# A change to a kernel

A Trainium2 kernel in raw Bass. Each change is traced through the code before it is run; then its result is given, and at the end why.

## The inputs

From the reference program:

~~~python
kernel_name = 'mk_decoder_preln_d1_seqx_r4_e81e9e'
~~~

The reference program's inputs, by name, type and shape:

~~~text
x: float32 [16, 256, 256]
ctx_1024: float32 [16, 256, 256]
L0_attn_W_qkv: float32 [16, 256, 48]
L0_attn_W_out: float32 [16, 16, 256]
L0_xattn_ifgate_w: float32 [16, 768]
L0_xattn_ifgate_b: float32 [16]
L0_xattn_outnorm_w: float32 [256]
L0_ffn_router_w: float32 [256, 8]
L0_ffn_router_b: float32 [8]
L0_ffn_expert_up: float32 [8, 1024, 256]
L0_ffn_expert_down: float32 [8, 256, 1024]
~~~

## The kernel

This version passes the check below. Parts that the changes do not touch are left out, as marked.

~~~python
import numpy as np
import concourse.bass as bass
from concourse import mybir
from contextlib import ExitStack
F32 = mybir.dt.float32
BF = mybir.dt.bfloat16
I32 = mybir.dt.int32
ALU = mybir.AluOpType
ACT = mybir.ActivationFunctionType
AX = mybir.AxisListType
B, S, D = 16, 256, 256
NT = B * 2
NH = 16
MH = 8
E = 8
TOK = B * S
NTILE = 71
REG = TOK + 128
XROWS = E * REG + (NTILE - TOK * 2 // 128) * 128
ROW = 260
NEG = -1.0e30
KF1 = 3
NQ = 3
LAG = 9
EARLY = 16
TBATCH = 9
ONES = float(np.array([0x3F803F80], np.uint32).view(np.float32)[0])
C_ID, C_MASK, C_U, C_SEL, C_M0, C_M1, C_TOK, C_EK, C_J, C_DUMP, C_RB, C_S0, C_IN, C_DN, C_END = (
    0, 128, 256, 384, 416, 417, 418, 450, 458, 529, 530, 538, 540, 544, 552)
class Signal:
    def __init__(self, sem, keys, step=1):
        self.sem = sem
        self.value = {k: step * (i + 1) for i, k in enumerate(keys)}
    def at(self, *key):
        return self.value.get(key, 0)
class Chain:
    def __init__(self, sem):
        self.sem, self.n = sem, 0
    def up(self):
        self.n += 1
        return 1
class Waits:
    def __init__(self, e):
        self.e, self.have = e, {}
    def wait_ge(self, sem, n):
        if n > self.have.get(id(sem), 0):
            self.have[id(sem)] = n
            self.e.wait_ge(sem, n)
def ok(b):
    return 0 <= b < B
# ... lines 51 to 207 left out
def of(steps, kind):
    return [s[1:] for s in steps if s[0] == kind]
def build(nc, x, ctx_in, ctx_t, wqkv, wout, wg, bg, gain, wr, br, wup, wdn, cst, out):
    xs = nc.dram_tensor("xs_scr", (XROWS, ROW), F32, kind="Internal").ap()
    osc = nc.dram_tensor("o_scr", (B, D * S), F32, kind="Internal").ap()
    qsc = nc.dram_tensor("q_scr", (B, 128, 2048), BF, kind="Internal").ap()
    gsc = nc.dram_tensor("g_scr", (9, 128, 256), BF, kind="Internal").ap()
    st = ExitStack()
    with st:
        def sb(name, shape, dt, c=st):
            return c.enter_context(nc.sbuf_tensor(name, shape, dt))
        def sem(name):
            return st.enter_context(nc.semaphore(name))
        def sig(name, keys, step=1):
            return Signal(sem(name), keys, step)
        pairs = [st.enter_context(nc.psum_tensor(f"pair{i}", [128, 2, 512], F32)) for i in range(4)]
        banks = [pairs[i // 2][:, i % 2, :] for i in range(8)]
        XB = sb("XB", [128, NT, ROW], F32)
        WU = sb("WU", [128, E * 4096], BF)
        CF = sb("CF", [128, C_END], F32)
# ... lines 228 to 234 left out
        WR = sb("WR", [128, 2, 8], F32)
        BG = sb("BG", [128, 24], F32)
        EM = sb("EM", [128, 2, 128], F32)
        GN = sb("GN", [128, 2], F32)
        dsel = sb("dsel", [128, 2, 32], F32)
        stat = sb("stat", [128, 2, 2, 6], F32)
        LS = sb("LS", [128, 4, 2, 5], F32)
        STG = sb("STG", [128, 2, 512], F32)
        idf = CF[:, C_ID:C_ID + 128]
# ... lines 244 to 246 left out
        def xb(b):
            return XB[:, 2 * b:2 * b + 2, 0:256]
# ... lines 249 to 251 left out
        RBie = sb("RBie", [128, EARLY], I32)
        t8ie = sb("t8ie", [128, E], I32)
        PMe = sb("PMe", [128, E], F32)
# ... lines 255 to 257 left out
        K = sb("K", [128, NQ, 2, 2, 256], F32, ca)
        Q = sb("Q", [128, NQ, 2, 256], F32, ca)
        Mp = sb("Mp", [128, 2, 2, 4, 32], BF, ca)
        MT = sb("MT", [128, 2, 256], BF, ca)
# ... lines 262 to 271 left out
        QN = sb("QN", [128, 2, 256], F32, ca)
        CnT = sb("CnT", [128, 2, 256], F32, ca)
        SPL = sb("SPL", [128, 2, 2048], BF, ca)
        Gq = sb("Gq", [128, 512], F32, ca)
        G = Gq[:, :].rearrange("p (k t c) -> p k t c", k=2, t=2)
# ... lines 277 to 280 left out
        MM = sb("MM", [64, 256], F32, ca)
# ... lines 282 to 285 left out
        PT = sb("PT", [128, 4, 2048], F32, ca)
        WQf = PT[:, 0, 0:1536].rearrange("p (k c) -> p k c", k=2)
        WO = OTs[:, 0:2, :]
# ... lines 289 to 293 left out
        LR = sb("LR", [128, 2, 3, 2, 256], BF, cl)
        CX = sb("CX", [128, 2, 2, 256], F32, cl)
        Q1 = sb("Q1", [128, 3072], BF, cl)
        cl.close()
        NX, NY, NF = 8, 3, NTILE - EARLY
        Hh = sb("Hh", [128, 2, 1024], BF)
        Hl = sb("Hl", [128, 2, 1024], BF)
        XTs = sb("XTs", [128, 2, 2, 2, 128], BF)
        yt = sb("yt", [128, 2, 256], F32)
        ix = sb("ix", [128, NX, 2], F32)
        TE = sb("TE", [128, NF], F32)
        TEi = sb("TEi", [128, NF], I32)
        RBi = sb("RBi", [128, NF], I32)
        RB = sb("RB", [128, NF], F32)
        t8 = sb("t8", [128, 8, E], F32)
        t8i = sb("t8i", [128, E], I32)
        cni = sb("cni", [128, E], I32)
        te8 = sb("te8", [128, 67, E], F32)[:, 0:NF, :]
        spare = sb("spare", [128, 168], F32)
        WD = sb("WD", [128, E * 4096], BF)
        WDO = [*range(5), *range(8, 32), *range(5, 8)]
        QS = (WD[:, 5120:8192], Q1[:, :])
        QB = [q[:, 0:2048].rearrange("p (a h k c) -> p a h k c", a=2, h=2, k=2) for q in QS]
        QC = [q[:, 2048:3072].rearrange("p (h k c) -> p h k c", h=2, k=2) for q in QS]
        cb = ExitStack()
        OB = sb("OB", [128, 512], F32)
# ... lines 320 to 322 left out
        hh = sb("hh", [128, 2, 256], F32)
        x3T = sb("x3T", [128, 2, 256], F32)
        SD = sb("SD", [128, 3, 4, 256], F32, cb)
        cb.close()
        XS = XB[:, 0:NX, :]
        Yf = XB[:, NX:NX + NY, 0:256]
        Hf = sb("Hf", [128, 2, 1024], F32)
        steps = list(attn_steps())
        bsteps = list(mlstm_steps())
        dvc, poc = Chain(sem("dve_chain")), Chain(sem("pool_chain"))
        l_c, l_w, l_wo, l_wg, l_z = sem("l_c"), (sem("l_w0"), sem("l_w1")), sem("l_wo"), sem("l_wg"), sem("l_z")
        l_x = [sem(f"l_x{i}") for i in range(4)]
        XPARTS = ((0, 2), (2, 4), (4, 16), (16, 32))
        def x_lane(b):
            return l_x[next(i for i, (t0, t1) in enumerate(XPARTS) if t0 <= 2 * b < t1)]
# ... lines 338 to 342 left out
        def chunk(c):
            dst, src, width = (WU, wup, 128) if c < 32 else (WD, wdn, 256)
            k = c if c < 32 else WDO[c - 32]
            v = dst[:, 1024 * k:1024 * k + 1024].rearrange("p (a h w) -> p a h w", h=2, w=width)
            return src[:, 512 * k:512 * k + 512], v[:, :, 0, :], v[:, :, 1, :], STG[:, c % 2, :].rearrange("p (a w) -> p a w", w=width)
        lns = [s[:2] for s in steps + bsteps if s[0] in ("A0s", "A6s", "B5s")]
        LNK = {k: i % 4 for i, k in enumerate(lns)}
# ... lines 350 to 379 left out
        def pair_of(*user):
            return pairs[place[user] % 4]
        def pair_free(w, *user):
            if place[user] >= 4:
                released(w, *users[place[user] - 4])
        def pair_left(w, k):
            released(w, *[u for i, u in enumerate(users) if i % 4 == k][-1])
# ... lines 387 to 416 left out
        def spl(b):
            return SPL[:, b % 2, :].rearrange("p (s h k c) -> p s h k c", s=2, h=2, k=2)
        def blk(n):
            return PT[:, n % 4, :]
        def high(t):
            return t.bitcast(BF).rearrange("p (c h) -> p c h", h=2)[:, :, 1]
# ... lines 423 to 429 left out
        UN = {u: i for i, u in enumerate(us)}
# ... lines 431 to 437 left out
        t_eb, t_ci, t_rb, l_ze = sem("t_eb"), sem("t_ci"), sem("t_rb"), sem("l_ze")
        tiles = [(j,) for j in range(NTILE)]
        halves = [(j, k) for j in range(NTILE) for k in range(2)]
        l_xs = [sem(f"l_xs{k}") for k in range(NX)]
        l_y = [sem(f"l_y{k}") for k in range(NY)]
        fT, fxh, fxl, fw, fdn, fy1, fy = (sig(n, tiles) for n in ("fT", "fxh", "fxl", "fw", "fdn", "fy1", "fy"))
        upm, gel, hhi, hlo = (sig(n, halves) for n in ("upm", "gel", "hhi", "hlo"))
        xtb, yb = banks[0], (banks[1], banks[4])
        parts = 8 * NTILE + LAG
        within = len(of(bsteps, "moe")) - 1
        def upb(j, k):
            return banks[2 + k] if j < EARLY or j % 2 == 0 else banks[5 + k]
        def upb_before(j):
            return j - 1 if j <= EARLY else j - 2
        def table(first, last, j):
            return first[:, j:j + 1] if j < EARLY else last[:, j - EARLY:j - EARLY + 1]
        def xs_at(j):
            return 16 * (j // NX + 1)
        def y_at(j):
            return 16 * (j // NY + 1)
        ZS, ZD = pairs[0], pairs[1]
        ob, den, tb = banks[4], banks[5], banks[6]
        sums = banks[7][:, 0:32].rearrange("p (t c) -> p t c", t=2)
        cnt = banks[7][:, 96:136]
        ISQ = float(1.0 / (32.0 ** 0.5))
# ... lines 463 to 484 left out
        def gate_rows(q):
            return slice(64 * q, 64 * q + 64)
        def lgp(b):
            c = 32 + 32 * (b // 2 % 2)
            return banks[7][:, c:c + 32]
        RV = CF[:, C_MASK + 64:C_MASK + 64 + 224].rearrange("p (k t c) -> p k t c", k=7, c=8)
        LG, PR, EQ, KY, O1, O2, TOT = (RV[:, k] for k in range(7))
        WV = WGf[:, :, :].rearrange("p a c -> p (a c)")
        MX, SM, KM, W2 = (WV[:, 32 + 4 * k:36 + 4 * k] for k in range(4))
        SS = WV[:, 48:56].rearrange("p (k t) -> p k t", k=2)
        CNT = WV[:, 56:64]
        MB = WV[:, 80:96].bitcast(BF)
        SLI = WV[:, 96:112].bitcast(I32).rearrange("p (r k t) -> p r k t", r=2, k=2)
        ek = CF[:, C_EK:C_EK + 8].rearrange("p (a c) -> p a c", a=1).broadcast_to([128, 4, E])
        def bt(v):
            return v.rearrange("p (t a) -> p t a", a=1).broadcast_to([128, 4, E])
# ... lines 501 to 650 left out
        def tensor_gates(e, w, kind, q, ps):
            if kind == "GT":
                w.wait_ge(g_act.sem, g_act.at("tanh", q))
                for k in range(2):
                    for tt in range(2):
                        t = e.transpose(ps[0:64, 256 * k + 128 * tt:256 * k + 128 * tt + 128], G[:, k, tt, gate_rows(q)], idf)
            else:
                w.wait_ge(g_act.sem, g_act.at("em", q))
                for tt in range(2):
                    t = e.transpose(ps[:, 64 * tt:64 * tt + 64], cs_[:, 128 * tt:128 * tt + 128], idf[0:64, 0:64])
            t.then_inc(g_pe.sem, 1)
# ... lines 662 to 675 left out
        def odd_to(b):
            return b if b % 2 else b - 1
        def heads(u):
            if u < 2:
                return ((u, 0, 0, 0, 256),)
            return ((0, 1, 0, 128, 128), (1, 1, 128, 128, 128))
# ... lines 682 to 808 left out
        def tensor_moe(e, w):
            def transposes(j):
                w.wait_ge(l_xs[j % NX], xs_at(j))
                w.wait_ge(fxl.sem, fxl.at(j - 1))
                for dk in range(2):
                    t = e.transpose(xtb[:, 256 * (j % 2) + 128 * dk:256 * (j % 2) + 128 * dk + 128], XS[:, j % NX, 128 * dk:128 * dk + 128], idf)
                t.then_inc(fT.sem, 1)
            reg = {}
            hands = [e.alloc_register(f"te{k}") for k in range(16)]
            def load8(j):
                if j % 8:
                    return {}
                w.wait_ge(t_eb if j < EARLY else t_rb, 1)
                n = min(8, NTILE - j)
                own = hands[j % 16:j % 16 + n]
                e.reg_load(own, TEie[0:1, j:j + n] if j < EARLY else TEi[0:1, j - EARLY:j - EARLY + n])
                return {j + k: e.snap(own[k], min_val=0, max_val=7) for k in range(n)}
            def part(g):
                if g < 0:
                    w.wait_ge(sd_.sem, sd_.at(B - 1, 2))
                    transposes(0)
                    w.wait_ge(w_lo, 64)
                    return
                j, fm = divmod(g, 8)
                if j < NTILE:
                    r = j % 2
                    if fm == 0:
                        w.wait_ge(fxl.sem, fxl.at(j))
                        reg.update(load8(j))
                    k = fm // 4
                    if fm % 4 == 0:
                        w.wait_ge(gel.sem, gel.at(upb_before(j), k))
                    n = 0
                    for dk in range(2):
                        for hw, hx in ((0, 0), (0, 1), (1, 0)):
                            off = 512 * fm + 256 * dk + 128 * hw
                            t = e.matmul(upb(j, k)[:, 128 * (fm % 4):128 * (fm % 4) + 128], WU[:, bass.ds(reg[j] * 4096 + off, 128)],
                                         XTs[:, r, hx, dk, :], start=n == 0, stop=n == 5)
                            n += 1
                    if fm % 4 == 3:
                        t.then_inc(upm.sem, 1)
                if g >= LAG:
                    i, fk = divmod(g - LAG, 8)
                    r = i % 2
                    w.wait_ge(hlo.sem, hlo.at(i, fk // 4))
                    if fk == 0:
                        w.wait_ge(ob_.sem, ob_.at(B - 1))
                        w.wait_ge(fy.sem, fy.at(i - 2))
                        w.wait_ge(fy1.sem, fy1.at(i - 2))
                    hsl = slice(128 * fk, 128 * fk + 128)
                    e.matmul(yb[r][:, 0:512], Hh[:, r, hsl], WD[:, bass.ds(reg[i] * 4096 + 512 * fk, 512)], start=fk == 0, stop=False,
                             skip_group_check=True)
                    t = e.matmul(yb[r][:, 0:256], Hl[:, r, hsl], WD[:, bass.ds(reg[i] * 4096 + 512 * fk, 256)], start=False, stop=fk == 7,
                                 skip_group_check=True)
                    if fk == 7:
                        t.then_inc(fdn.sem, 1)
                if fm == KF1 and j + 1 < NTILE:
                    transposes(j + 1)
            return part
        def ln_stats(e, w, kind, b):
# ... lines 869 to 875 left out
            for tt in range(2):
                e.bn_stats(stat[:, k % 2, tt, 0:6], src[:, tt, :]).then_inc(dvc.sem, dvc.up())
            w.wait_ge(dvc.sem, dvc.n)
            for tt in range(2):
                e.bn_aggr(mv[:, tt, 0:2], stat[:, k % 2, tt, 0:6]).then_inc(dvc.sem, dvc.up())
            w.wait_ge(dvc.sem, dvc.n)
            e.tensor_scalar(mv[:, :, 2], mv[:, :, 1], 1e-5, None, ALU.add).then_inc(var.sem, 1)
        def vector_setup(e, w):
            w.wait_ge(l_c, 16)
            e.tensor_copy(idb[:, :], idf)
            e.tensor_copy(mkb[:, :], CF[:, C_MASK:C_MASK + 128])
            e.tensor_copy(sel[:, :, :], CF[:, C_S0:C_S0 + 2].rearrange("p (a c) -> p a c", c=1).broadcast_to([128, 2, 128]))
            e.tensor_copy(Ub[:, :], CF[:, C_U:C_U + 128]).then_inc(cbf, 1)
        QKV = (slice(0, 512), slice(512, 768))
# ... lines 890 to 973 left out
        def vector_gate_sums(e, w, m, ps):
            w.wait_ge(gate.sem, gate.at(m))
            e.tensor_tensor(G[:, :, :, 8 * m:8 * m + 8], ps.rearrange("p (t k h) -> p k t h", t=2, k=2),
                            BG[:, 0:16].rearrange("p (k a h) -> p k a h", k=2, a=1).broadcast_to([128, 2, 2, 8]), ALU.add).then_inc(ga_.sem, 1)
# ... lines 978 to 990 left out
        def vector_gate_ends(e, w, q, ps):
            w.wait_ge(g_pe.sem, g_pe.at("emT", q))
            e.tensor_scalar(EM[:, :, gate_rows(q)], ps[:, 0:128].rearrange("p (t c) -> p t c", t=2), 5e-5, None, ALU.add).then_inc(g_dve.sem, 1)
# ... lines 994 to 1011 left out
            def link(t):
                t.then_inc(dvc.sem, dvc.up())
                w.wait_ge(dvc.sem, dvc.n)
# ... lines 1015 to 1111 left out
        def over(v, n):
            return v.rearrange("p (a c) -> p a c", a=1).broadcast_to([128, n, E])
        def tile_nos(j, n):
            return CF[:, C_J + j:C_J + j + n].rearrange("p (j a) -> p j a", a=1).broadcast_to([128, n, E])
        def vector_first(e, w, link):
# ... lines 1117 to 1131 left out
            e.tensor_copy(TEie[:, :], TEe[:, :])
            e.tensor_copy(RBie[:, :], RBe[:, :]).then_inc(t_eb, 1)
        def vector_tables(e, w, link, n):
            if n == 0:
                e.tensor_copy(cni[:, :], CNT).then_inc(t_ci, 1)
                link(e.tensor_tensor(t8[:, 1, :], CNT, CF[:, C_RB:C_RB + 8], ALU.subtract))
                e.tensor_copy(t8[:, 5, :], PMe[:, :])
                link(e.tensor_scalar(t8i[:, :], t8[:, 1, :], 63.5, 1.0 / 128.0, ALU.add, ALU.mult))
                e.tensor_copy(t8[:, 2, :], t8i[:, :])
                link(e.tensor_tensor(t8[:, 5, 1:8], PMe[:, 1:8], PMe[:, 0:7], ALU.subtract))
                e.tensor_scalar(t8[:, 6, :], t8[:, 5, :], -128.0, None, ALU.mult)
                link(e.tensor_tensor(t8[:, 2, :], t8[:, 2, :], t8[:, 5, :], ALU.subtract))
                e.scalar_tensor_tensor(t8[:, 6, 0:7], t8[:, 5, 1:8], 128.0, t8[:, 6, 0:7], ALU.mult, ALU.add)
            elif n == 1:
                e.tensor_tensor_scan(t8[:, 4, :], t8[:, 2, :], t8[:, 2, :], 0.0, ALU.add, ALU.max)
                link(e.tensor_scalar(t8[:, 3, :], t8[:, 2, :], -128.0, float(REG), ALU.mult, ALU.add))
                e.tensor_scalar(t8[:, 7, :], t8[:, 5, :], 128.0, None, ALU.mult)
                link(e.tensor_tensor(te8[:, :, :], over(t8[:, 4, :], NF), tile_nos(0, NF), ALU.is_le))
                e.tensor_tensor(t8[:, 3, :], t8[:, 3, :], t8[:, 6, :], ALU.add)
                link(e.tensor_reduce(TE[:, :], te8[:, :, :], AX.X, ALU.add))
                e.tensor_scalar(TE[:, :], TE[:, :], 7.0, None, ALU.min)
            else:
                link(e.tensor_tensor(te8[:, :, :], te8[:, :, :], over(t8[:, 3, :], NF), ALU.mult))
                e.tensor_copy(TEi[:, :], TE[:, :])
                link(e.tensor_reduce(RB[:, :], te8[:, :, :], AX.X, ALU.add))
                link(e.scalar_tensor_tensor(RB[:, :], CF[:, C_J:C_J + NF], 128.0, RB[:, :], ALU.mult, ALU.add))
                e.tensor_scalar(RBi[:, :], RB[:, :], t8[:, 7, 0:1], None, ALU.add).then_inc(t_rb, 1)
        def vector_moe(e, w):
            def low(j):
                r = j % 2
                w.wait_ge(fxh.sem, fxh.at(j))
                e.tensor_tensor(XTs[:, r, 1, :, :], xtb[:, 256 * r:256 * r + 256].rearrange("p (k c) -> p k c", k=2), XTs[:, r, 0, :, :],
                                ALU.subtract).then_inc(fxl.sem, 1)
            def part(g):
                if g < 0:
                    low(0)
                    return
                j, fm = divmod(g, 8)
                if j < NTILE and fm % 4 == 3:
                    r, k = j % 2, fm // 4
                    hs = slice(512 * k, 512 * k + 512)
                    w.wait_ge(gel.sem, gel.at(j, k))
                    w.wait_ge(fdn.sem, fdn.at(j - 2))
                    e.tensor_copy(Hh[:, r, hs], Hf[:, r, hs]).then_inc(hhi.sem, 1)
                    w.wait_ge(hhi.sem, hhi.at(j, k))
                    e.tensor_tensor(Hl[:, r, hs], Hf[:, r, hs], Hh[:, r, hs], ALU.subtract).then_inc(hlo.sem, 1)
                if g >= LAG and (g - LAG) % 8 == 7:
                    i = (g - LAG) // 8
                    r = i % 2
                    w.wait_ge(fy1.sem, fy1.at(i))
                    if i >= NY:
                        w.wait_ge(l_y[i % NY], y_at(i - NY))
                    e.scalar_tensor_tensor(Yf[:, i % NY, :], yb[r][:, 0:256], ix[:, i % NX, 1:2], yt[:, r, :], ALU.mult, ALU.add).then_inc(fy.sem, 1)
                if fm == KF1 and j + 1 < NTILE:
                    low(j + 1)
            return part
        def scaled(e, k, src, dst):
            for tt in range(2):
                t = e.activation(dst[:, tt, :], src[:, tt, :], ACT.Identity, bias=LS[:, k, tt, 4:5], scale=LS[:, k, tt, 3:4])
            return t
        def scalar_attn(e, w):
            for kind, b, P in steps:
                if kind == "weights" and b < 2:
                    w.wait_ge(l_w[b], 16)
                    e.activation(WQh[:, :, QKV[b]], WQf[:, :, QKV[b]], ACT.Copy).then_inc(wqh, 1)
                elif kind == "A0n":
                    w.wait_ge(rstd.sem, rstd.at("A0s", b))
# ... lines 1199 to 1265 left out
        def scalar_context(e, w, b):
            w.wait_ge(l_cx, 16 * (b + 1))
            w.wait_ge(l_sp[b % 2], 16 * (b // 2))
            w.wait_ge(gate.sem, gate.at(b - 2))
            e.activation(spl(b)[:, 1, 0, :, :], CnT[:, :, :], ACT.Copy).then_inc(ch_.sem, 1)
        def scalar_norm2(e, w, b):
            w.wait_ge(rstd.sem, rstd.at("A6s", b))
            w.wait_ge(qT.sem, qT.at(b - 1))
            scaled(e, LNK["A6s", b], xb(b), QN).then_inc(qn_.sem, 1)
        def scalar_queries(e, w, m, ps):
            w.wait_ge(qT.sem, qT.at(m))
            w.wait_ge(l_sp[m % 2], 16 * (m // 2))
            w.wait_ge(gate.sem, gate.at(m - 2))
            e.activation(spl(m)[:, 0, 0, :, :], ps.rearrange("p (k c) -> p k c", k=2), ACT.Copy).then_inc(qnh.sem, 1)
# ... lines 1280 to 1326 left out
        def scalar_moe(e, w):
            def high(j):
                r = j % 2
                w.wait_ge(fT.sem, fT.at(j))
                w.wait_ge(upm.sem, upm.at(j - 2, 1))
                e.activation(XTs[:, r, 0, :, :], xtb[:, 256 * r:256 * r + 256].rearrange("p (k c) -> p k c", k=2), ACT.Copy).then_inc(fxh.sem, 1)
            def part(g):
                if g < 0:
                    high(0)
                    return
                j, fm = divmod(g, 8)
                if j < NTILE and fm % 4 == 3:
                    r, k = j % 2, fm // 4
                    hs = slice(512 * k, 512 * k + 512)
                    w.wait_ge(upm.sem, upm.at(j, k))
                    w.wait_ge(hlo.sem, hlo.at(j - 2, k))
                    e.activation(Hf[:, r, hs], upb(j, k), ACT.Gelu).then_inc(gel.sem, 1)
                if g >= LAG and (g - LAG) % 8 == 7:
                    i = (g - LAG) // 8
                    r = i % 2
                    w.wait_ge(fdn.sem, fdn.at(i))
                    w.wait_ge(fw.sem, fw.at(i))
                    w.wait_ge(fy.sem, fy.at(i - 2))
                    e.activation(yt[:, r, :], yb[r][:, 256:512], ACT.Copy, scale=ix[:, i % NX, 1:2]).then_inc(fy1.sem, 1)
                if fm == KF1 and j + 1 < NTILE:
                    high(j + 1)
            return part
        def rstds(e, w, kind, b):
            mv = LS[:, LNK[kind, b], :, :]
            w.wait_ge(var.sem, var.at(kind, b))
            w.wait_ge(p_init.sem, p_init.at("half"))
            e.tensor_tensor(mv[:, :, 3], mv[:, :, 2], mhalf[:, 0:2], ALU.pow).then_inc(poc.sem, poc.up())
            w.wait_ge(poc.sem, poc.n)
            for tt in range(2):
                t = e.tensor_scalar(mv[:, tt, 4:5], mv[:, tt, 0:1], mv[:, tt, 3:4], -1.0, ALU.mult, ALU.mult)
            t.then_inc(rstd.sem, 1)
        def pool_split(e, w, c):
            _, hi, lo, s = chunk(c)
            w.wait_ge(l_st[c % 2], 16 * (c // 2 + 1))
            e.tensor_copy(hi, s).then_inc(poc.sem, poc.up())
            w.wait_ge(poc.sem, poc.n)
            e.tensor_tensor(lo, s, hi, ALU.subtract).then_inc(w_lo, 1)
        def gpsimd_attn(e, w):
            e.memset(mhalf[:, :], -0.5).then_inc(p_init.sem, 1)
            e.memset(Vp[:, :, :, :], 0.0).then_inc(poc.sem, poc.up())
            e.memset(Mp[:, :, :, :], 0.0).then_inc(p_init.sem, 1)
            w.wait_ge(poc.sem, poc.n)
# ... lines 1374 to 1379 left out
            def causal(v, n, done):
                dg = v.rearrange("p (g c) -> p g c", g=n)[:, :, 0:128]
                e.affine_select(out=dg, in_=dg, pattern=[[0, n], [1, 128]], compare_op=ALU.is_ge, fill=0.0, base=0,
                                channel_multiplier=-1).then_inc(done.sem, 1)
# ... lines 1384 to 1408 left out
        def pool_context(e, w, b):
            w.wait_ge(ch_.sem, ch_.at(b))
            e.tensor_tensor(spl(b)[:, 1, 1, :, :], CnT[:, :, :], spl(b)[:, 1, 0, :, :], ALU.subtract).then_inc(cl_.sem, 1)
        def gpsimd_mlstm(e, w, experts):
            for kind, b, u in bsteps:
                if kind == "split":
                    _, hi, lo, s = chunk(b)
                    w.wait_ge(w_hi, b - 31)
                    e.tensor_tensor(lo, s, hi, ALU.subtract).then_inc(w_lo, 1)
                elif kind == "B4p":
                    w.wait_ge(ms_.sem, ms_.at(b))
# ... lines 1420 to 1426 left out
                elif kind == "sc":
# ... lines 1428 to 1430 left out
                    e.indirect_dma_start(
                        out=xs, out_offset=bass.IndirectOffsetOnAxis(ap=SLI[:, m % 2, k, tt:tt + 1], axis=0), in_=XB[:, 4 * m + tt, :],
                        in_offset=None, bounds_check=XROWS - 1, oob_is_err=True).then_inc(l_sc[n % 4], 16)
                elif kind == "moe":
                    experts(b)
        def gpsimd_moe(e, w):
            def weights(j):
                q = j % NX
                w.wait_ge(t_eb if j < EARLY else t_rb, 1)
                w.wait_ge(l_xs[q], xs_at(j))
                w.wait_ge(fT.sem, fT.at(min(j, 1)))
                w.wait_ge(fy.sem, fy.at(j - NX))
                e.tensor_scalar(ix[:, q, 0:1], XS[:, q, 259:260], table(TEe, TE, j), XS[:, q, 258:259], ALU.is_equal, ALU.mult).then_inc(poc.sem, poc.up())
                w.wait_ge(poc.sem, poc.n)
                e.tensor_tensor(ix[:, q, 1:2], ix[:, q, 0:1], XS[:, q, 257:258], ALU.add).then_inc(fw.sem, 1)
            def part(g):
                if g < 0:
                    weights(0)
                    return
                j, fm = divmod(g, 8)
                if g >= LAG and (g - LAG) % 8 == 7:
                    i = (g - LAG) // 8
                    w.wait_ge(fy.sem, fy.at(i))
                    if i:
                        w.wait_ge(l_y[(i - 1) % NY], y_at(i - 1))
                    e.indirect_dma_start(
                        out=out, out_offset=bass.IndirectOffsetOnAxis(ap=XS[:, i % NX, 256:257].bitcast(I32), axis=0), in_=Yf[:, i % NY, :],
                        in_offset=None, bounds_check=TOK + 127, oob_is_err=True, compute_op=ALU.add).then_inc(l_y[i % NY], 16)
                if fm == KF1 and j + 1 < NTILE:
                    weights(j + 1)
            return part
        def load_chunk(e, w, c):
            src, _, _, _ = chunk(c)
            if c >= 2:
                w.wait_ge(w_lo, c - 1)
            e.dma_start(STG[:, c % 2, :], src).then_inc(l_st[c % 2], 16)
        def contexts_t(e, w, b):
            w.wait_ge(ch_.sem, ch_.at(b - 1))
            w.wait_ge(cl_.sem, cl_.at(b - 1))
            e.dma_start(CnT[:, :, :], ctx_t[b]).then_inc(l_cx, 16)
        def queries_out(e, w, m):
            w.wait_ge(cl_.sem, cl_.at(m))
            w.wait_ge(qnl.sem, qnl.at(m))
            e.dma_start(qsc[m], SPL[:, m % 2, :]).then_inc(l_sp[m % 2], 16)
        def sync_attn(e, w):
            def load_x(i):
                t0, t1 = XPARTS[i]
                e.dma_start(XB[:, t0:t1, 0:256], xv[:, t0:t1, :]).then_inc(l_x[i], 16)
            e.dma_start(CF[:, :], cst).then_inc(l_c, 16)
            load_x(0)
            e.dma_start(WQf[:, :, 0:512], wqkv[:, :, 0:512]).then_inc(l_w[0], 16)
# ... lines 1482 to 1524 left out
        def merged(e, w, b):
            w.wait_ge(l_o, 32 * (b + 1))
            w.wait_ge(mT.sem, mT.at(b - 2))
            e.dma_start(Mm[:, b % 2, :, :], osc[b, :].rearrange("(k p s) -> p k s", p=128, s=256)).then_inc(l_m[b % 2], 16)
        def gates_out(e, w, q):
            w.wait_ge(g_dve.sem, g_dve.at("pp", q))
            for k in range(2):
                e.dma_start(gsc[6 * k:6 * k + 3, gate_rows(q), :].rearrange("k p c -> p k c"), pp[:, 3 * k:3 * k + 3, :]).then_inc(l_g, 16)
        def contexts(e, w, b):
            w.wait_ge(t2m.sem, t2m.at(B - 1, 1))
            w.wait_ge(pvb.sem, pvb.at(b - 2, 2))
            e.dma_start(CX[:, b % 2, :, :], ctx_in[b].rearrange("(t p) d -> p t d", p=128)).then_inc(l_cb[b % 2], 16)
        def queries(e, w, b):
            r = b % 2
            w.wait_ge(s_.sem, s_.at(b - 2, 2))
            w.wait_ge(qb_z, min(b, 1) + 1)
            w.wait_ge(l_sp[r], 16 * (b // 2 + 1))
            e.dma_start(QC[r].rearrange("p h k c -> p (h k c)"), qsc[b, :, 1024:2048]).then_inc(l_q[r], 16)
            for j in range(4):
                e.dma_start(QB[r][32 * j:32 * j + 32, j % 2, :, :, :].rearrange("p h k c -> p (h k c)"),
                            qsc[b, 32 * j:32 * j + 32, 0:1024]).then_inc(l_q[r], 16)
        def decays(e, w, b):
            r = b % 2
            w.wait_ge(d_.sem, d_.at(b - 2, 2))
            w.wait_ge(lr_z, 1)
            w.wait_ge(l_on, 48)
            w.wait_ge(l_g, 32 * (b // 8 + 1))
            for j in range(4):
                hv = gsc[:, 8 * b:8 * b + 8, :].rearrange("q (k j) c -> q k j c", j=4)[:, :, j, :]
                e.dma_start(LR[32 * j:32 * j + 6, r, 0, :, :], hv[0:6]).then_inc(l_lr[r], 16)
                e.dma_start(LR[32 * j:32 * j + 6, r, 1 + j % 2, :, :], hv[3:9]).then_inc(l_lr[r], 16)
        def sync_mlstm(e, w):
# ... lines 1557 to 1587 left out
            for c in range(E):
                z = e.value_load(cni[0:1, c:c + 1], min_val=REG * c, max_val=REG * c + TOK)
                e.dma_start(xs[bass.ds(z, 128), :], xs[E * REG:E * REG + 128, :]).then_inc(l_ze, 16)
            for k in range(4):
                w.wait_ge(l_sc[k], 16 * 16)
            w.wait_ge(l_ze, 16 * E)
        def tile_rows(e, w, j):
            w.wait_ge(t_eb if j < EARLY else t_rb, 1)
            if j >= NX:
                w.wait_ge(l_y[(j - NX) % NY], y_at(j - NX))
            src = RBie[0:1, j:j + 1] if j < EARLY else RBi[0:1, j - EARLY:j - EARLY + 1]
            row = e.value_load(src, min_val=0, max_val=XROWS - 128)
            e.dma_start(XS[:, j % NX, :], xs[bass.ds(row, 128), :]).then_inc(l_xs[j % NX], 16)
        def sync_moe(e, w):
            for j in range(EARLY, NTILE):
                tile_rows(e, w, j)
            for j in range(NTILE - NY, NTILE):
                w.wait_ge(l_y[j % NY], y_at(j))
        with nc.Block() as block:
            @block.sync
            def _(e):
                w = Waits(e)
                sync_attn(e, w)
                sync_mlstm(e, w)
                sync_moe(e, w)
            @block.gpsimd
            def _(e):
                w = Waits(e)
                gpsimd_attn(e, w)
                experts = gpsimd_moe(e, w)
                gpsimd_mlstm(e, w, experts)
                for g in range(within, parts):
                    experts(g)
                for j in range(NTILE - NY, NTILE):
                    w.wait_ge(l_y[j % NY], y_at(j))
            @block.scalar
            def _(e):
                w = Waits(e)
                scalar_attn(e, w)
                experts = scalar_moe(e, w)
                scalar_mlstm(e, w, experts)
                for g in range(within, parts):
                    experts(g)
            @block.vector
            def _(e):
                w = Waits(e)
                vector_setup(e, w)
                vector_attn(e, w)
                experts = vector_moe(e, w)
                vector_mlstm(e, w, experts)
                for g in range(within, parts):
                    experts(g)
            @block.tensor
            def _(e):
                w = Waits(e)
                tensor_attn(e, w)
                experts = tensor_moe(e, w)
                tensor_mlstm(e, w, experts)
                for g in range(within, parts):
                    experts(g)
_INS = ["x", "ctx", "ctxt", "wqkv", "wout", "wg", "bg", "gain", "wr", "br", "wup", "wdn", "cst"]
def constants():
# ... lines 1650 to 1665 left out
    c[:, C_S0 + 1] = (p % 32 == 2) | (p % 32 == 3)
    c[:, C_TOK:C_TOK + 32] = 128 * np.arange(32)[None, :] + p[:, None]
    c[:, C_EK:C_EK + 8] = 8 - np.arange(8)
    c[:, C_J:C_J + NTILE] = np.arange(NTILE)
    c[:, C_DUMP] = TOK + p
    c[:, C_RB:C_RB + 8] = REG * np.arange(8)
    return c
# ... lines 1673 to 1687 left out
def kernel(**inputs):
    import concourse.bacc as _bacc
    from concourse import mybir as _mybir
    from concourse.bass_utils import run_bass_kernel_spmd as _run
    arrays = layout(inputs)
    nc = _bacc.Bacc("TRN2", target_bir_lowering=False, num_devices=1)
    args = [nc.dram_tensor(n + "_in", arrays[n].shape, F32, kind="ExternalInput").ap() for n in _INS]
    out = nc.dram_tensor("out_d", (TOK + 128, D), F32, kind="ExternalOutput").ap()
    build(nc, *args, out)
    r = _run(nc, [{n + "_in": arrays[n] for n in _INS}], core_ids=[0])
    return r.results[0]["out_d"][:TOK].reshape(B, S, D)
~~~

## The check

Each version is built for the chip and then run in the instruction-level simulator with its race detector on. The run must end, and the outputs must be finite and agree with the reference within bounds. A version can fail by a data race, a semaphore race, a deadlock, NaN or inf, wrong values, a read of memory that it has not written, or a refusal by the build. The simulator fills memory that was never written with NaN and refuses most reads of bytes that still belong to an earlier tile. The race detector takes semaphore waits and drains, with what follows from them, as order. Queue order serves between TensorE's matmuls and transposes, except in the row-tile case below; on another engine it does not order a compute instruction's write after an earlier compute instruction's read, whatever the distance. It also counts as data races, when nothing orders them, two engines on one PSUM bank and 32-partition quadrant, reads included; two matmuls from different row tiles of one tiling mode into one bank and quadrant; and two Pool instructions in which different Q7 cores both read or both write the same 16 partitions, the cores being counted from each operand's start partition. A wait on an engine's compute instruction covers its earlier compute instructions. Most reads of SBUF or PSUM bytes last written under another tensor's name are refused, padding included.

## Change 1, to the kernel above

~~~diff
--- before.py
+++ after.py
@@ -14,9 +14,10 @@
 MH = 8
 E = 8
 TOK = B * S
-NTILE = 71
+NTILE = 68
+PAIRS = range(56, 60)
 REG = TOK + 128
-XROWS = E * REG + (NTILE - TOK * 2 // 128) * 128
+XROWS = E * REG + 128
 ROW = 260
 NEG = -1.0e30
 KF1 = 3
@@ -25,8 +26,8 @@
 EARLY = 16
 TBATCH = 9
 ONES = float(np.array([0x3F803F80], np.uint32).view(np.float32)[0])
-C_ID, C_MASK, C_U, C_SEL, C_M0, C_M1, C_TOK, C_EK, C_J, C_DUMP, C_RB, C_S0, C_IN, C_DN, C_END = (
-    0, 128, 256, 384, 416, 417, 418, 450, 458, 529, 530, 538, 540, 544, 552)
+C_ID, C_MASK, C_U, C_SEL, C_M0, C_M1, C_TOK, C_EK, C_J, C_DUMP, C_RB, C_S0, C_IN, C_DN, C_POS, C_STEP, C_SIDE, C_END = (
+    0, 128, 256, 384, 416, 417, 418, 450, 458, 474, 475, 483, 485, 489, 497, 549, 565, 566)
 class Signal:
     def __init__(self, sem, keys, step=1):
         self.sem = sem
@@ -305,11 +306,12 @@
         TEi = sb("TEi", [128, NF], I32)
         RBi = sb("RBi", [128, NF], I32)
         RB = sb("RB", [128, NF], F32)
-        t8 = sb("t8", [128, 8, E], F32)
-        t8i = sb("t8i", [128, E], I32)
+        t8 = sb("t8", [128, 15, E], F32)
+        t8i = sb("t8i", [128, 2, E], I32)
+        TX = sb("TX", [128, 2, NF], F32)
+        PI = sb("PI", [128, len(PAIRS), 2], I32)
         cni = sb("cni", [128, E], I32)
-        te8 = sb("te8", [128, 67, E], F32)[:, 0:NF, :]
-        spare = sb("spare", [128, 168], F32)
+        spare = sb("spare", [128, 528], F32)
         WD = sb("WD", [128, E * 4096], BF)
         WDO = [*range(5), *range(8, 32), *range(5, 8)]
         QS = (WD[:, 5120:8192], Q1[:, :])
@@ -323,6 +325,7 @@
         hh = sb("hh", [128, 2, 256], F32)
         x3T = sb("x3T", [128, 2, 256], F32)
         SD = sb("SD", [128, 3, 4, 256], F32, cb)
+        te8 = SD[:, 2, :, :].rearrange("p a c -> p (a c)")[:, 0:NF * 2 * E].rearrange("p (j c) -> p j c", c=2 * E)
         cb.close()
         XS = XB[:, 0:NX, :]
         Yf = XB[:, NX:NX + NY, 0:256]
@@ -444,7 +447,14 @@
         upm, gel, hhi, hlo = (sig(n, halves) for n in ("upm", "gel", "hhi", "hlo"))
         xtb, yb = banks[0], (banks[1], banks[4])
         parts = 8 * NTILE + LAG
+        fyt = sig("fyt", [(j,) for j in PAIRS])
+        def turned(g):
+            return (g - LAG - 9) // 8 if g >= LAG and (g - LAG) % 8 == 1 else -1
         within = len(of(bsteps, "moe")) - 1
+        def rows_of(j):
+            if j not in PAIRS:
+                return ((0, 0, 128),)
+            return ((0, 0, 64), (1, 64, 64)) if j < PAIRS[-1] else ((0, 0, 64),)
         def upb(j, k):
             return banks[2 + k] if j < EARLY or j % 2 == 0 else banks[5 + k]
         def upb_before(j):
@@ -452,9 +462,9 @@
         def table(first, last, j):
             return first[:, j:j + 1] if j < EARLY else last[:, j - EARLY:j - EARLY + 1]
         def xs_at(j):
-            return 16 * (j // NX + 1)
+            return 16 * (j // NX + 1) + (16 if j >= PAIRS[0] and j % NX <= PAIRS[-1] % NX else 0)
         def y_at(j):
-            return 16 * (j // NY + 1)
+            return 16 * sum(len(rows_of(i)) for i in range(j % NY, j + 1, NY))
         ZS, ZD = pairs[0], pairs[1]
         ob, den, tb = banks[4], banks[5], banks[6]
         sums = banks[7][:, 0:32].rearrange("p (t c) -> p t c", t=2)
@@ -822,7 +832,14 @@
                 n = min(8, NTILE - j)
                 own = hands[j % 16:j % 16 + n]
                 e.reg_load(own, TEie[0:1, j:j + n] if j < EARLY else TEi[0:1, j - EARLY:j - EARLY + n])
-                return {j + k: e.snap(own[k], min_val=0, max_val=7) for k in range(n)}
+                found = {(j + k, 0): e.snap(own[k], min_val=0, max_val=7) for k in range(n)}
+                if j == PAIRS[0]:
+                    n = len(PAIRS)
+                    own_b = hands[(j + 8) % 16:(j + 8) % 16 + n]
+                    e.reg_load(own_b, TEi[64:65, j - EARLY:j - EARLY + n])
+                    found.update({(j + k, 1): e.snap(own_b[k], min_val=0, max_val=7) for k in range(n)})
+                    found.update({(j + k, 2 + h): e.snap(o[k], min_val=0, max_val=7) for h, o in enumerate((own, own_b)) for k in range(n)})
+                return found
             def part(g):
                 if g < 0:
                     w.wait_ge(sd_.sem, sd_.at(B - 1, 2))
@@ -838,13 +855,14 @@
                     k = fm // 4
                     if fm % 4 == 0:
                         w.wait_ge(gel.sem, gel.at(upb_before(j), k))
-                    n = 0
-                    for dk in range(2):
-                        for hw, hx in ((0, 0), (0, 1), (1, 0)):
-                            off = 512 * fm + 256 * dk + 128 * hw
-                            t = e.matmul(upb(j, k)[:, 128 * (fm % 4):128 * (fm % 4) + 128], WU[:, bass.ds(reg[j] * 4096 + off, 128)],
-                                         XTs[:, r, hx, dk, :], start=n == 0, stop=n == 5)
-                            n += 1
+                    for h, r0, nr in rows_of(j):
+                        n = 0
+                        for dk in range(2):
+                            for hw, hx in ((0, 0), (0, 1), (1, 0)):
+                                off = 512 * fm + 256 * dk + 128 * hw
+                                t = e.matmul(upb(j, k)[:, 128 * (fm % 4) + r0:128 * (fm % 4) + r0 + nr], WU[:, bass.ds(reg[j, h] * 4096 + off, 128)],
+                                             XTs[:, r, hx, dk, r0:r0 + nr], start=n == 0, stop=n == 5)
+                                n += 1
                     if fm % 4 == 3:
                         t.then_inc(upm.sem, 1)
                 if g >= LAG:
@@ -856,12 +874,29 @@
                         w.wait_ge(fy.sem, fy.at(i - 2))
                         w.wait_ge(fy1.sem, fy1.at(i - 2))
                     hsl = slice(128 * fk, 128 * fk + 128)
-                    e.matmul(yb[r][:, 0:512], Hh[:, r, hsl], WD[:, bass.ds(reg[i] * 4096 + 512 * fk, 512)], start=fk == 0, stop=False,
-                             skip_group_check=True)
-                    t = e.matmul(yb[r][:, 0:256], Hl[:, r, hsl], WD[:, bass.ds(reg[i] * 4096 + 512 * fk, 256)], start=False, stop=fk == 7,
+                    if i not in PAIRS:
+                        e.matmul(yb[r][:, 0:512], Hh[:, r, hsl], WD[:, bass.ds(reg[i, 0] * 4096 + 512 * fk, 512)], start=fk == 0, stop=False,
                                  skip_group_check=True)
+                        t = e.matmul(yb[r][:, 0:256], Hl[:, r, hsl], WD[:, bass.ds(reg[i, 0] * 4096 + 512 * fk, 256)], start=False, stop=fk == 7,
+                                     skip_group_check=True)
+                    else:
+                        for h, r0, nr in rows_of(i):
+                            for ob_c in range(2):
+                                n = 0
+                                for hw, hx in ((0, Hh), (0, Hl), (1, Hh)):
+                                    off = 512 * fk + 256 * hw + 128 * ob_c
+                                    t = e.matmul(yb[r][:, 128 * ob_c + r0:128 * ob_c + r0 + nr], WD[:, bass.ds(reg[i, 2 + h] * 4096 + off, 128)],
+                                                 hx[:, r, 128 * fk + r0:128 * fk + r0 + nr], start=fk == 0 and n == 0, stop=fk == 7 and n == 2,
+                                                 skip_group_check=True)
+                                    n += 1
                     if fk == 7:
                         t.then_inc(fdn.sem, 1)
+                i = turned(g)
+                if i in PAIRS:
+                    w.wait_ge(fy1.sem, fy1.at(i))
+                    for ob_c in range(2):
+                        t = e.transpose(yb[i % 2][:, 256 + 128 * ob_c:384 + 128 * ob_c], yt[:, i % 2, 128 * ob_c:128 * ob_c + 128], idf)
+                    t.then_inc(fyt.sem, 1)
                 if fm == KF1 and j + 1 < NTILE:
                     transposes(j + 1)
             return part
@@ -1132,30 +1167,48 @@
             e.tensor_copy(TEie[:, :], TEe[:, :])
             e.tensor_copy(RBie[:, :], RBe[:, :]).then_inc(t_eb, 1)
         def vector_tables(e, w, link, n):
+            flat = t8[:, :, :].rearrange("p k c -> p (k c)")
+            early, sizes, ends, bounds, nxt, held, step = (flat[:, 8 * a:8 * b] for a, b in ((1, 2), (2, 4), (4, 6), (6, 8), (8, 10), (10, 12), (12, 14)))
+            pairs_end, first_row = flat[:, 112:113], flat[:, 113:114]
+            place_ = CF[:, C_POS:C_POS + NF]
+            groups = place_.rearrange("p (j a) -> p j a", a=1).broadcast_to([128, NF, 2 * E])
+            def each_(v):
+                return v.rearrange("p (a c) -> p a c", a=1).broadcast_to([128, NF, 2 * E])
             if n == 0:
                 e.tensor_copy(cni[:, :], CNT).then_inc(t_ci, 1)
-                link(e.tensor_tensor(t8[:, 1, :], CNT, CF[:, C_RB:C_RB + 8], ALU.subtract))
-                e.tensor_copy(t8[:, 5, :], PMe[:, :])
-                link(e.tensor_scalar(t8i[:, :], t8[:, 1, :], 63.5, 1.0 / 128.0, ALU.add, ALU.mult))
-                e.tensor_copy(t8[:, 2, :], t8i[:, :])
-                link(e.tensor_tensor(t8[:, 5, 1:8], PMe[:, 1:8], PMe[:, 0:7], ALU.subtract))
-                e.tensor_scalar(t8[:, 6, :], t8[:, 5, :], -128.0, None, ALU.mult)
-                link(e.tensor_tensor(t8[:, 2, :], t8[:, 2, :], t8[:, 5, :], ALU.subtract))
-                e.scalar_tensor_tensor(t8[:, 6, 0:7], t8[:, 5, 1:8], 128.0, t8[:, 6, 0:7], ALU.mult, ALU.add)
+                e.tensor_copy(early[:, 0:1], PMe[:, 0:1])
+                e.tensor_copy(PI[:, :, :].rearrange("p k h -> p (k h)"), CF[:, C_SIDE:C_SIDE + 1].broadcast_to([128, 2 * len(PAIRS)]))
+                link(e.tensor_tensor(flat[:, 0:8], CNT, CF[:, C_RB:C_RB + 8], ALU.subtract))
+                e.tensor_scalar(t8i[:, 0, :], flat[:, 0:8], -0.5, 1.0 / 128.0, ALU.add, ALU.mult)
+                e.tensor_scalar(t8i[:, 1, :], flat[:, 0:8], 63.5, 1.0 / 128.0, ALU.add, ALU.mult)
+                link(e.tensor_tensor(early[:, 1:8], PMe[:, 1:8], PMe[:, 0:7], ALU.subtract))
+                link(e.tensor_copy(sizes, t8i[:, :, :].rearrange("p k c -> p (k c)")))
+                e.tensor_scalar(held[:, 0:8], sizes[:, 0:8], 128.0, None, ALU.mult)
+                e.tensor_scalar(held[:, 8:16], sizes[:, 0:8], 128.0, None, ALU.mult)
+                link(e.tensor_tensor(sizes[:, 8:16], sizes[:, 8:16], sizes[:, 0:8], ALU.subtract))
+                link(e.tensor_tensor(sizes[:, 0:8], sizes[:, 0:8], early, ALU.subtract))
             elif n == 1:
-                e.tensor_tensor_scan(t8[:, 4, :], t8[:, 2, :], t8[:, 2, :], 0.0, ALU.add, ALU.max)
-                link(e.tensor_scalar(t8[:, 3, :], t8[:, 2, :], -128.0, float(REG), ALU.mult, ALU.add))
-                e.tensor_scalar(t8[:, 7, :], t8[:, 5, :], 128.0, None, ALU.mult)
-                link(e.tensor_tensor(te8[:, :, :], over(t8[:, 4, :], NF), tile_nos(0, NF), ALU.is_le))
-                e.tensor_tensor(t8[:, 3, :], t8[:, 3, :], t8[:, 6, :], ALU.add)
-                link(e.tensor_reduce(TE[:, :], te8[:, :, :], AX.X, ALU.add))
-                e.tensor_scalar(TE[:, :], TE[:, :], 7.0, None, ALU.min)
+                e.tensor_tensor_scan(ends, sizes, sizes, 0.0, ALU.add, ALU.max)
+                e.tensor_scalar(nxt[:, 0:7], early[:, 1:8], 128.0, None, ALU.mult)
+                e.memset(nxt[:, 15:16], 0.0)
+                link(e.tensor_copy(nxt[:, 7:15], held[:, 0:8]))
+                e.tensor_tensor(step, nxt, held, ALU.subtract)
+                link(e.tensor_scalar(pairs_end, ends[:, 7:8], float(NTILE - len(PAIRS) - EARLY), None, ALU.max))
+                e.tensor_scalar(first_row, early[:, 0:1], 128.0, None, ALU.mult)
+                link(e.scalar_tensor_tensor(bounds, ends, pairs_end, ends, ALU.min, ALU.add))
+                e.tensor_tensor(step, step, CF[:, C_STEP:C_STEP + 16], ALU.add)
+                link(e.tensor_tensor(te8, each_(bounds), groups, ALU.is_le))
+                e.tensor_scalar(TX[:, 1, :], place_, bounds[:, 7:8], 64.0, ALU.min, ALU.mult)
+                link(e.tensor_reduce(TE[:, :], te8, AX.X, ALU.add))
             else:
-                link(e.tensor_tensor(te8[:, :, :], te8[:, :, :], over(t8[:, 3, :], NF), ALU.mult))
+                link(e.tensor_tensor(te8, te8, each_(step), ALU.mult))
+                e.tensor_scalar(TX[:, 0, :], TE[:, :], 8.0, -8.0, ALU.is_ge, ALU.mult)
+                link(e.tensor_reduce(RB[:, :], te8, AX.X, ALU.add))
+                e.tensor_tensor(TE[:, :], TE[:, :], TX[:, 0, :], ALU.add)
+                link(e.scalar_tensor_tensor(RB[:, :], RB[:, :], first_row, TX[:, 1, :], ALU.add, ALU.add))
+                link(e.tensor_scalar(TE[:, :], TE[:, :], 7.0, None, ALU.min))
                 e.tensor_copy(TEi[:, :], TE[:, :])
-                link(e.tensor_reduce(RB[:, :], te8[:, :, :], AX.X, ALU.add))
-                link(e.scalar_tensor_tensor(RB[:, :], CF[:, C_J:C_J + NF], 128.0, RB[:, :], ALU.mult, ALU.add))
-                e.tensor_scalar(RBi[:, :], RB[:, :], t8[:, 7, 0:1], None, ALU.add).then_inc(t_rb, 1)
+                e.tensor_copy(RBi[:, :], RB[:, :]).then_inc(t_rb, 1)
         def vector_moe(e, w):
             def low(j):
                 r = j % 2
@@ -1175,8 +1228,13 @@
                     e.tensor_copy(Hh[:, r, hs], Hf[:, r, hs]).then_inc(hhi.sem, 1)
                     w.wait_ge(hhi.sem, hhi.at(j, k))
                     e.tensor_tensor(Hl[:, r, hs], Hf[:, r, hs], Hh[:, r, hs], ALU.subtract).then_inc(hlo.sem, 1)
-                if g >= LAG and (g - LAG) % 8 == 7:
-                    i = (g - LAG) // 8
+                i = turned(g)
+                if i in PAIRS:
+                    w.wait_ge(fyt.sem, fyt.at(i))
+                    w.wait_ge(l_y[i % NY], y_at(i - NY))
+                    e.tensor_scalar(Yf[:, i % NY, :], yb[i % 2][:, 256:512], ix[:, i % NX, 1:2], None, ALU.mult).then_inc(fy.sem, 1)
+                i = (g - LAG) // 8
+                if g >= LAG and (g - LAG) % 8 == 7 and i not in PAIRS:
                     r = i % 2
                     w.wait_ge(fy1.sem, fy1.at(i))
                     if i >= NY:
@@ -1347,7 +1405,10 @@
                     w.wait_ge(fdn.sem, fdn.at(i))
                     w.wait_ge(fw.sem, fw.at(i))
                     w.wait_ge(fy.sem, fy.at(i - 2))
-                    e.activation(yt[:, r, :], yb[r][:, 256:512], ACT.Copy, scale=ix[:, i % NX, 1:2]).then_inc(fy1.sem, 1)
+                    if i not in PAIRS:
+                        e.activation(yt[:, r, :], yb[r][:, 256:512], ACT.Copy, scale=ix[:, i % NX, 1:2]).then_inc(fy1.sem, 1)
+                    else:
+                        e.activation(yt[:, r, :], yb[r][:, 0:256], ACT.Copy).then_inc(fy1.sem, 1)
                 if fm == KF1 and j + 1 < NTILE:
                     high(j + 1)
             return part
@@ -1434,6 +1495,8 @@
                 elif kind == "moe":
                     experts(b)
         def gpsimd_moe(e, w):
+            def row_nos(i, h):
+                return PI[:, i - PAIRS[0], h:h + 1] if i in PAIRS else XS[:, i % NX, 256:257].bitcast(I32)
             def weights(j):
                 q = j % NX
                 w.wait_ge(t_eb if j < EARLY else t_rb, 1)
@@ -1441,6 +1504,9 @@
                 w.wait_ge(fT.sem, fT.at(min(j, 1)))
                 w.wait_ge(fy.sem, fy.at(j - NX))
                 e.tensor_scalar(ix[:, q, 0:1], XS[:, q, 259:260], table(TEe, TE, j), XS[:, q, 258:259], ALU.is_equal, ALU.mult).then_inc(poc.sem, poc.up())
+                for h, r0, nr in rows_of(j) if j in PAIRS else ():
+                    w.wait_ge(poc.sem, poc.n)
+                    e.tensor_copy(PI[r0:r0 + nr, j - PAIRS[0], h:h + 1], XS[r0:r0 + nr, q, 256:257].bitcast(I32)).then_inc(poc.sem, poc.up())
                 w.wait_ge(poc.sem, poc.n)
                 e.tensor_tensor(ix[:, q, 1:2], ix[:, q, 0:1], XS[:, q, 257:258], ALU.add).then_inc(fw.sem, 1)
             def part(g):
@@ -1453,9 +1519,12 @@
                     w.wait_ge(fy.sem, fy.at(i))
                     if i:
                         w.wait_ge(l_y[(i - 1) % NY], y_at(i - 1))
-                    e.indirect_dma_start(
-                        out=out, out_offset=bass.IndirectOffsetOnAxis(ap=XS[:, i % NX, 256:257].bitcast(I32), axis=0), in_=Yf[:, i % NY, :],
-                        in_offset=None, bounds_check=TOK + 127, oob_is_err=True, compute_op=ALU.add).then_inc(l_y[i % NY], 16)
+                    for h, r0, nr in rows_of(i):
+                        if h:
+                            w.wait_ge(l_y[i % NY], y_at(i) - 16)
+                        e.indirect_dma_start(
+                            out=out, out_offset=bass.IndirectOffsetOnAxis(ap=row_nos(i, h), axis=0), in_=Yf[:, i % NY, :], in_offset=None,
+                            bounds_check=TOK + 127, oob_is_err=True, compute_op=ALU.add).then_inc(l_y[i % NY], 16)
                 if fm == KF1 and j + 1 < NTILE:
                     weights(j + 1)
             return part
@@ -1595,9 +1664,14 @@
             w.wait_ge(t_eb if j < EARLY else t_rb, 1)
             if j >= NX:
                 w.wait_ge(l_y[(j - NX) % NY], y_at(j - NX))
-            src = RBie[0:1, j:j + 1] if j < EARLY else RBi[0:1, j - EARLY:j - EARLY + 1]
-            row = e.value_load(src, min_val=0, max_val=XROWS - 128)
-            e.dma_start(XS[:, j % NX, :], xs[bass.ds(row, 128), :]).then_inc(l_xs[j % NX], 16)
+            if j not in PAIRS:
+                src = RBie[0:1, j:j + 1] if j < EARLY else RBi[0:1, j - EARLY:j - EARLY + 1]
+                row = e.value_load(src, min_val=0, max_val=XROWS - 128)
+                e.dma_start(XS[:, j % NX, :], xs[bass.ds(row, 128), :]).then_inc(l_xs[j % NX], 16)
+                return
+            for p in (0, 64):
+                row = e.value_load(RBi[p:p + 1, j - EARLY:j - EARLY + 1], min_val=0, max_val=XROWS - 128)
+                e.dma_start(XS[p:p + 64, j % NX, :], xs[bass.ds(row, 64), :]).then_inc(l_xs[j % NX], 16)
         def sync_moe(e, w):
             for j in range(EARLY, NTILE):
                 tile_rows(e, w, j)
@@ -1666,7 +1740,14 @@
     c[:, C_S0 + 1] = (p % 32 == 2) | (p % 32 == 3)
     c[:, C_TOK:C_TOK + 32] = 128 * np.arange(32)[None, :] + p[:, None]
     c[:, C_EK:C_EK + 8] = 8 - np.arange(8)
-    c[:, C_J:C_J + NTILE] = np.arange(NTILE)
+    c[:, C_J:C_J + EARLY] = np.arange(EARLY)
+    full = [j for j in range(EARLY, NTILE) if j not in PAIRS]
+    for n, j in enumerate(full + list(PAIRS)):
+        c[:, C_POS + j - EARLY] = 2 * n
+        c[64:, C_POS + j - EARLY] += j in PAIRS
+    c[:, C_STEP:C_STEP + 16] = REG
+    c[:, C_STEP + 7] = -7 * REG
+    c[:, C_SIDE] = TOK + 64 + p % 64
     c[:, C_DUMP] = TOK + p
     c[:, C_RB:C_RB + 8] = REG * np.arange(8)
     return c
~~~

### Trace

1. Hunks in order.
- Constants: NTILE 71→68, PAIRS 56..59, XROWS = E*REG+128; C_J is cut to 16 columns, and C_POS (52), C_STEP (16), C_SIDE (1) are added.
- SBUF: `t8`, `t8i`, `TX`, `PI`, `spare` resized or new; `te8` becomes a view of `SD[:, 2]`.
- Signals: `fyt`, `turned`, `rows_of`, `xs_at`, `y_at`.
- TensorE: `load8` returns keyed handles; up-projection by halves; a transposed down-projection for pairs in `yb`; transposes back.
- VectorE: new `vector_tables`; a `fy` branch for pairs.
- ScalarE: a copy of `yb[r][:, 0:256]` for pairs.
- Pool: `PI` copies, two scatters per pair. Sync: two 64-row loads per pair. Host constants follow.

2. Space and the `te8` view. NF = 52, so 52*16 = 832 floats fit the 1024 of `SD[:, 2]`. `SD` is 12 KiB, and `Hf`, allocated after `cb.close()`, is 8 KiB; `SD[:, 2]` starts 8 KiB in, so `Hf` at that base ends where the view begins. The growth of `t8`, `t8i`, `TX`, `PI` and `spare` (224+32+416+32+1440 bytes) equals the 2144 bytes of the old `te8`. The last earlier reads of `SD[:, 2]` and their ordering before `te8` are in left-out lines.

3. Do the tables give right rows? `t8i[0]` rounds (cnt-0.5)/128, so remainders 65..127 round up; `t8i[1]` is the ceiling. Their difference marks remainders 1..64 as halves. `ends` is cumulative, `pairs_end = max(ends[7], 48)`, and `bounds = min(ends, pairs_end) + ends`, in 64-row units.
Capacity: 64 full slots less 16 early is units 0..95; pair units 96..102 make seven. With 63 full and 8 halves, one half takes a spare full slot and seven remain. With 67 full and 1 half, units 96..101 go to full tiles and 102 to the half. Both fit.
Rows: at an end of full tiles the step is REG + 128*early(e+1) - held(e); at c=7 it is held(0) - held(7) - 7*REG; for halves the term `min(place_, bounds[:, 7:8])*64` has stopped growing, so held(e+1)-held(e)+REG is right. The last step reaches E*REG, whose 128 rows exist.

4. Vector order in the tables. Each reader is behind a `link`: `sizes` is read after `link(e.tensor_copy(sizes...))`; `step += C_STEP` comes after the `pairs_end` link covers `step = nxt - held`; TE's addition of `TX[:, 0]` comes after the RB reduction's link; TEi is copied after the linked minimum. A wait covers that engine's earlier instructions, and the flat ranges 8..114 lie inside 120. This holds.

5. Semaphore totals. `xs_at(56)` = 16*8+16 = 144: seven earlier loads plus two of 16 give 9*16. `xs_at(64)` = 160, and `xs_at(60)` = 128 with no extra. `y_at` sums one or two scatters per tile of a slot; tile 59 has one. The second scatter waits for `y_at(i) - 16`, the first one's completion. The counts agree.

6. Scatter indices. For h=0, partitions 0..63 carry row numbers and 64..127 carry TOK+64+p%64 from `C_SIDE`. Padding in a half numbers from TOK upward and stays below TOK+64, so indices within one DMA are unique, as the Trainium skill's DMA page requires for accumulating scatters. VectorE's fill of `PI` precedes `t_rb`, which Pool waits for. The `PI` copies start at partition 0 or 64, with `w.wait_ge(poc.sem, poc.n)` before each and after the last, so Q7 cores are ordered.

7. Can the new turn-back loop hang? Tile 56: ScalarE raises `fy1` at g = 9+448+7 = 464; TensorE and VectorE act at g = 466, since `turned(466)` = (466-18)//8 = 56. Pool waits for `fy` at its g = 464, and VectorE needs only `l_y` of tile 53 there. TensorE's next use of that bank, tile 58 at g = 473, waits for `fy.at(56)`. For tile 59 `turned` is at 490, inside parts = 553. No cycle shows.

8. Registers. At j=56 `own = hands[8:16]` and `own_b = hands[0:4]`, which held tiles 48..51; the down-projection then stands at (448-9)//8 = 54, held in `hands[6]`, so nothing live is overwritten. The register cost of repeated `snap` calls is not printed.

9. Up-projection by halves. Each (fm, h) group runs six matmuls, start at n=0 and stop at n=5, before the next group begins in that bank. A later start clears bits, but the finished groups are never added to again. Their data stay. Correct.

10. Does the same hold for the pair down-projection? The lines are `for h...: for ob_c in range(2):` with `start=fk == 0 and n == 0`, all into `yb[r]`, one 2 KiB bank, all 128 partitions. The four groups cover columns 0..63 (h0, ob0), 128..191 (h0, ob1), 64..127 (h1, ob0) and 192..255 (h1, ob1), and each stays open over fk = 0..7.
Tile 56, fk=0: (h0, ob0) starts, then adds n=1 and n=2. (h0, ob1) then issues a matmul with start. By the Trainium skill's PSUM page that clears the written bits of the whole bank in all four quadrants, not only its 64 columns. So columns 0..63 keep their data with clear bits. (h1, ob0) and (h1, ob1) start too; after fk=0 only columns 192..255 have bits set.
fk=1: (h0, ob0), n=0 has start False and finds clear bits, so it overwrites columns 0..63 and the fk=0 sum is lost. The same befalls columns 128..191 and 64..127. From n=1 on bits are set and fk=1..7 accumulate. The middle trip fk=4 adds properly, and fk=7 ends with seven eighths of the hidden sum in three of four groups.
Tile 59 with one half has two groups; ob0 loses fk=0 there.

11. Is this hidden by anything? `skip_group_check=True` removes the group check. The non-pair branch starts once over columns 0..511 and only adds afterwards, so it escapes. No memset seeds the bank, and the skill says such a mistake raises no error.

12. Do real rows reach pair tiles? The sum of ceilings over experts exceeds 64 unless all eight counts are multiples of 128, and 64 full slots exist; some halves or full tiles then land at units 96 and up. Their rows have nonzero weights in `ix[:, :, 1:2]`, and one eighth of the 1024 hidden units missing from half or more of their output features is far beyond rounding.

13. Remaining reads. Transposing `yt` per 128-column block into `yb` columns 256..511 gives rows by features, and `fyt` orders the VectorE read. In tile 59 the unwritten columns hold finite values of earlier tiles and go to dump rows.

14. Weighing: waits, indices and tables hold where printed. The certain fault, on every schedule, is the four interleaved accumulation groups with separate starts in one bank. The run should finish with finite outputs that disagree for tokens served by tiles 56..59. The unseen register cost and the left-out `SD` ordering are lesser risks. Forecast: wrong values.

Verdict before the run: it gives wrong values (chance of passing: 7 in 100).

### Result

The version failed with a data race.

~~~text
RaceCondition: Serialization hazard (Pool instruction with Q7 core 4 reading SBUF partitions 64-79 then Pool instruction with Q7 core 0 reading SBUF partitions 64-79): the earlier instruction completes at semaphore $226 >= 288 and engine Pool has only waited for $226 >= 272 when the current instruction issues; two Q7 cores both reading, or both writing, the same 16 SBUF partitions at the same time can corrupt data and hang the Pool engine (seen on trn2 hardware). Make the Pool engine wait for the earlier instruction's completion before it issues the current one.
Earlier instruction:
I-3372 :  PL DMACopy out=[dt.float32@out_d_set:[[256, 4224], [1, 256]]] in=[dt.float32@XB_set+2600:[[8320, 128], [1, 256]], dt.int32@XB_set+1556:[[8320, 128], [1, 1]], R[Pool_val_4223_3370]] queue=qPoolDynamic mode=Copy oob_is_err=True cce_op=AluOpType.add single_packet=False ant_dge_precooked=False  update:S[l_y2]+=16
Current instruction:
I-3378 :  PL TensorCopy wait:S[pool_chain]>=140 out=[dt.int32@PI_set+513:[[8, 64], [1, 1]]] in=[dt.int32@XB_set+532736:[[8320, 64], [1, 1]]]  update:S[pool_chain]++1
~~~

## Trying a fix

The offset 1556 = 5*260+256 and Yf offset 2600 = 10*260 identify the earlier instruction as tile 53's scatter on `l_y2`, complete at 18*16 = 288. Pool issues it at g = 440, having waited only for tile 50's 272. At g = 443 `weights(56)` runs the added `e.tensor_copy(PI[r0:r0 + nr, ...])`; for h=1 its operand starts at partition 64, so core 0 reads partitions 64-79, which core 4 reads for the scatter. The `poc` waits order compute only. The newest scatter before `weights(j)` is always j-3, and older ones are already awaited, so waiting for `y_at(j - NY)` before each h=1 copy covers tiles 56 to 58. Separately, step 10's fault stands: repeated starts in one `yb` bank clear the other groups' bits, so only the bank's first matmul may start.

~~~diff
--- before.py
+++ after.py
@@ -887,5 +887,5 @@
                                     off = 512 * fk + 256 * hw + 128 * ob_c
                                     t = e.matmul(yb[r][:, 128 * ob_c + r0:128 * ob_c + r0 + nr], WD[:, bass.ds(reg[i, 2 + h] * 4096 + off, 128)],
-                                                 hx[:, r, 128 * fk + r0:128 * fk + r0 + nr], start=fk == 0 and n == 0, stop=fk == 7 and n == 2,
+                                                 hx[:, r, 128 * fk + r0:128 * fk + r0 + nr], start=fk == 0 and h + ob_c + n == 0, stop=fk == 7 and n == 2,
                                                  skip_group_check=True)
                                     n += 1
@@ -1506,4 +1506,6 @@
                 e.tensor_scalar(ix[:, q, 0:1], XS[:, q, 259:260], table(TEe, TE, j), XS[:, q, 258:259], ALU.is_equal, ALU.mult).then_inc(poc.sem, poc.up())
                 for h, r0, nr in rows_of(j) if j in PAIRS else ():
+                    if h:
+                        w.wait_ge(l_y[j % NY], y_at(j - NY))
                     w.wait_ge(poc.sem, poc.n)
                     e.tensor_copy(PI[r0:r0 + nr, j - PAIRS[0], h:h + 1], XS[r0:r0 + nr, q, 256:257].bitcast(I32)).then_inc(poc.sem, poc.up())
~~~

Pool waits only for a scatter it has already issued, so no deadlock cycle arises, and the `poc` waits order the shifted copy before later Pool instructions. With one start per tile, the first write of each other column group meets clear bits and overwrites, then accumulates; the groups' columns are disjoint. The residual risks are a table or row error in the pair tiles, or a race later than tile 56 that this stop hid. Passing is more likely than not. Chance of passing: 77 in 100.

The patched version passed the check.

The run confirms the patch as a whole, though not on a chip. The `l_y` wait cures the race. It gives up the overlap of each h=1 copy with the scatter of tile j-3, whose completion Pool would await anyway before its next scatter. No run tested the start edit alone: it follows the bank-wide clearing rule, but the runs do not show that this check would have refused the repeated starts.

## Why change 1 failed

The check's rule for Pool decides it: two Q7 cores must not both read, or both write, the same 16 partitions together, cores being counted from each operand's start partition. The Trainium skill's GPSIMD page adds that consecutive Pool instructions do not synchronise the cores. Before the change, the printed compute instructions and scatters of `gpsimd_moe` all began at partition 0, so each core kept its own rows. A chip could be harmed too: the message reports corruption and hangs on hardware.

The trace in hindsight. Step 6 went wrong. It said the `PI` copies "start at partition 0 or 64", then "so Q7 cores are ordered", having checked only the `poc` waits. It took the neighbours for compute instructions and never compared the preceding `e.indirect_dma_start(`, which ends in `.then_inc(l_y[i % NY], 16)`. Step 14's "waits, indices and tables hold" repeats the error.

Step 10's bank argument follows the PSUM page, but step 14 called it "the certain fault" and forecast wrong values from it. The first run stopped at the race, and the patched version has a single start per tile, so neither run tests that forecast for this check. By that page a chip would lose the fk=0 sums of every group but the last in each pair tile; not run.

To carry over. When a Pool compute instruction is added whose operands start at another partition than those of the Pool instructions around it, map its Q7 cores against Pool DMAs still in flight as well as Pool compute. Where different cores both read or both write the same 16 partitions, look for a wait or a drain that covers the earlier instruction; for a DMA, a wait on its own semaphore does.
